# A change to a kernel

A Trainium2 kernel in raw Bass. Each change is traced through the code before it is run; then its result is given, and at the end why.

## The inputs

From the reference program:

~~~python
kernel_name = 'mk_gps_d1_gnn_r8_cc8d86'
~~~

The reference program's inputs, by name, type and shape:

~~~text
x: float32 [1250, 512]
src: int32 [41250]
dst: int32 [41250]
L0_gnn_lin_W: float32 [512, 512]
L0_gnn_lin_b: float32 [512]
L0_gnn_lin_a: float32 [512]
L0_gnn_conv_W1: float32 [2, 512, 512]
L0_gnn_conv_b1: float32 [2, 512]
L0_gnn_conv_a: float32 [2]
L0_gnn_conv_W2: float32 [2, 512, 512]
L0_gnn_conv_b2: float32 [2, 512]
L0_gnn_bn_gamma: float32 [2, 512]
L0_gnn_bn_beta: float32 [2, 512]
L0_mix_w_qkv: float32 [512, 1536]
L0_mix_w_out: float32 [512, 512]
L0_mix_b_out: float32 [512]
L0_mix_ln_scale: float32 [512]
L0_ffn_gfc1_w: float32 [512, 512]
L0_ffn_gfc1_b: float32 [512]
L0_ffn_gfc2_w: float32 [8, 512]
L0_ffn_gfc2_b: float32 [8]
L0_ffn_W1: float32 [256, 512]
L0_ffn_b1: float32 [256]
L0_ffn_W2: float32 [512, 256]
L0_ffn_b2: float32 [512]
L0_ffn_ln_g: float32 [512]
L0_ffn_ln_b: float32 [512]
L0_ffn_tv_W1: float32 [8, 256, 512]
L0_ffn_tv_b1: float32 [8, 256]
L0_ffn_tv_W2: float32 [8, 512, 256]
L0_ffn_tv_b2: float32 [8, 512]
L0_ffn_tv_ln_g: float32 [8, 512]
L0_ffn_tv_ln_b: float32 [8, 512]
~~~

## The kernel

This version passes the check below. Parts that the changes do not touch are left out, as marked.

~~~python
from contextlib import ExitStack
import concourse.bass as bass
from concourse import mybir
F32 = mybir.dt.float32
F16 = mybir.dt.float16
I32 = mybir.dt.int32
ALU = mybir.AluOpType
ACT = mybir.ActivationFunctionType
AX = mybir.AxisListType
N, D, H, F, E, L, EDGES = 1250, 512, 8, 256, 8, 2, 41250
DH = D // H
P = 125
T = N // P
P16 = P // 16 * 16
KB = D // 128
FB = F // 128
CH = 2 * P
J = N // CH
COLS = EDGES // P
WIN = 50
NWIN = N // WIN
NW = P
WC = 16
BAND = 8
SPAN = BAND * T
RUN = 4
KEYS = COLS + WC
WK = T * WIN
OH_S, OH_D = WC * 128, WC * SPAN
OHS = 2 * (OH_S + OH_D)
HT = T // 2
LN_EPS, BN_EPS, LN_MERGE = 1e-5, 1e-5, 0.03
F16_EXACT = 2048.0
LO_TILES = 8
TURN = {"xn": 0, "mix": HT, "bn": HT + 1, "x2": HT + 1 + 2 * L, "out": 2 * HT + 1 + 2 * L}
BN_PARTS = ((0, KB - 1), (KB - 1, KB))
S_X, S_W, S_H, S_K, S_Q, S_M = 16.0, 256.0, 1 / 16, 256.0, 1024.0, 256.0
S_XW = 1 / (S_X * S_W)
COL = {}
# ... lines 40 to 42 left out
NCOL = sum(n for _, n in COL.values())
WEIGHTS = ["lin", "k", "q", "v", "out", "up0", "down0", "up1", "down1", "gate"]
SLOTS = 3
PE_EXPERTS = 4
WINDOWS = {"k": 2, "v": 2, "mix": 1}
USES = {
# ... lines 49 to 57 left out
RING = {"n": 2, "t": 4, "x": 2, "y": 2}
BANKS_FROM = {"q": ("t", "k", 17), "agg0": ("n", "mix", 9), "ffn2": ("t", "ffn1", 9)}
def before(family, phase, who=None, high=False):
    total = 0
    for name, uses, by, hi in USES[family]:
        if name == phase:
            return total
        if (who is None or by == who) and (hi or not high):
            total += uses
    raise KeyError(phase)
def pool_scales(t):
    return t % 2 == 1 and t < T - 2
def entry(family, phase):
    return next(u for u in USES[family] if u[0] == phase)
def first_window(phase):
    at = 0
    for name, per in WINDOWS.items():
        if name == phase:
            return at
        at += per * J
    raise KeyError(phase)
DONE_EARLY = first_window("mix") * WIN // P
def window_list(phase, i, part=0, parts=1):
    n = WINDOWS.get(phase, 0)
    own = range(n * part // parts, n * (part + 1) // parts)
    first = first_window(phase) if n else 0
    return [(n * i + (first + c), (n * i + first + c if isinstance(i, int) else first + c) % 2) for c in own]
assert sum(WINDOWS.values()) * J == NWIN and J == HT
READER = {"lin": ("t", "lin"), "k": ("t", "k"), "q": ("n", "q"), "v": ("n", "v"), "out": ("n", "m"), "up0": ("t", "up0"),
          "down0": ("t", "down0"), "up1": ("t", "up1"), "down1": ("t", "down1"), "gate": ("t", "gate")}
def gps_block(nc, dram):
    with ExitStack() as ctx:
        def sb(name, shape, dt=F32):
            return ctx.enter_context(nc.sbuf_tensor(name, shape, dt))
        def sem(name):
            return ctx.enter_context(nc.semaphore(name))
        ps = ctx.enter_context(nc.psum_tensor("ps", [128, 8, 512], F32))
        def bank(family, slot):
            if family == "t":
                return ps[:, slot, 0:CH]
            return ps[:, {"n": 0, "x": 4, "y": 6}[family] + slot, :]
        x = sb("x", [P, T, D])
        r1 = sb("r1", [128, T * D])
        r2 = sb("r2", [128, T * D])
# ... lines 102 to 105 left out
        def nat32(r):
            return r[0:P].rearrange("p (t c) -> p t c", t=T)
        def nat16(r):
            return r[0:P].bitcast(F16).rearrange("p (h t c) -> p h t c", h=2, t=T)
        def tr32(r):
            return r[:, 0:KB * N].rearrange("p (k n) -> p k n", k=KB)
        def tr16(r, blocks=KB):
            return r[:, 0:blocks * N].bitcast(F16).rearrange("p (h k n) -> p h k n", h=2, k=blocks)
        xn_nat, xn_t = nat32(r5), tr16(r1)
# ... lines 115 to 124 left out
        stage = sb("stage", [128, KB * D])
        wm32 = stage[:, :].rearrange("p (w n) -> p w n", w=2)
        wslot = sb("wslot", [128, SLOTS, 2, KB, D], F16)
# ... lines 128 to 142 left out
        ident = sb("ident", [128, 128])
# ... lines 144 to 164 left out
        std = sb("std", [128, T])
        lin_minus = sb("lin_minus", [128, 2 * KB])
        eps = sb("eps", [128, 3])
        rstd = sb("rstd", [128, T])
# ... lines 169 to 184 left out
        gfc2 = sb("gfc2", [128, KB, E])
        ints = r2[0:P, 0:2 * COLS].bitcast(I32).rearrange("p (a c) -> p a c", a=2)
        heads_i = r2[0:P, 700:700 + COLS].bitcast(I32)
        heads_lt = r2[0:NWIN, 1100:1100 + COLS]
        iota_i = r2[0:P, 1500:1500 + WK + NWIN].bitcast(I32)
        src_tile = r2[0:P, 2200:2200 + COLS]
        first = r2[0:NWIN, 2800:2802]
        lin_neg = r2[:, 3000:3000 + KB * CH].rearrange("p (m n) -> p m n", m=KB)
        first_i = r2[0:NWIN, 2802:2803].bitcast(I32)
        def col(name, i=0, n=1):
            return cols[:, COL[name][0] + i:COL[name][0] + i + n]
        got_edges, got_cols, got_rows, got_w = sem("got_edges"), sem("got_cols"), sem("got_rows"), sem("got_w")
        got_x = [sem(f"got_x{i}") for i in range(HT)]
# ... lines 198 to 202 left out
        def sems(*names):
            return (sem(n) for n in names)
        w_scaled, w_high, w_split = sems("w_scaled", "w_high", "w_split")
        lin_high, lin_low, lin_neg_ready = sems("lin_high", "lin_low", "lin_neg_ready")
        consts, iotas = sems("consts", "iotas")
        dve_step, pool_step = sems("dve_step", "pool_step")
        firsts, firsts_row, window_ready = sems("firsts", "firsts_row", "window_ready")
# ... lines 210 to 213 left out
        var_ready, std_ready, norm_ready, ln_done = sems("var_ready", "std_ready", "norm_ready", "ln_done")
# ... lines 215 to 219 left out
        xb_ready, b2_added, scaled, out_ready, last_ready = sems("xb_ready", "b2_added", "scaled", "out_ready", "last_ready")
        def wait_full(eng, family, phase, i):
            eng.wait_ge(full[family], before(family, phase) + i + 1)
        def wait_high(eng, family, phase, i):
            eng.wait_ge(high[family], before(family, phase, high=True) + i + 1)
        def wait_done(eng, family, phase, n):
            who = entry(family, phase)[2]
            eng.wait_ge(free[family, who], RING[family] + before(family, phase, who) + n)
        def wait_bank(pe, family, phase, i, slot):
            names = [u[0] for u in USES[family]]
            _, _, who, _ = entry(family, phase)
            pe.wait_ge(free[family, who], before(family, phase, who) + i + 1)
            if names.index(phase):
                last, uses, by, _ = USES[family][names.index(phase) - 1]
                if by != who:
                    pe.wait_ge(free[family, by], before(family, last, by) + uses + slot + 1)
            if phase in BANKS_FROM and slot < 2:
                family, last, uses = BANKS_FROM[phase]
                wait_done(pe, family, last, uses + slot)
        def wait_slot(eng, i):
            if i >= SLOTS:
                family, phase = READER[WEIGHTS[i - SLOTS]]
                eng.wait_ge(full[family], before(family, phase) + entry(family, phase)[1])
        def weight(name):
            return wslot[:, WEIGHTS.index(name) % SLOTS]
        def wait_weight(pe, name):
            pe.wait_ge(w_split, WEIGHTS.index(name))
        def quarter(ap, m):
            return ap.rearrange("p (k n) -> p k n", k=KB)[:, :, m * 128:(m + 1) * 128]
        def load_x(queue, pair):
            for lo, hi in ((0, P16), (P16, P)):
                queue.dma_start(x[lo:hi, 2 * pair:2 * pair + 2, :], dram["x"][lo:hi, 2 * pair:2 * pair + 2, :]).then_inc(got_x[pair], 16)
        block = ctx.enter_context(nc.Block())
        @block.sync
        def _(sp):
            load_x(sp, 0)
            sp.dma_start(stage[:, :], dram["w_lin"]).then_inc(got_w, 16)
            load_x(sp, 2)
            sp.dma_start(cols[:, :], dram["cols"]).then_inc(got_cols, 16)
            load_x(sp, 4)
            for lo, hi in ((0, P16), (P16, P)):
                sp.dma_start(ints[lo:hi], dram["edges"][lo:hi]).then_inc(got_edges, 16)
                sp.dma_start(heads_i[lo:hi], dram["heads"][lo:hi]).then_inc(got_edges, 16)
            sp.dma_start(gfc2[:, :, :], dram["gfc2"]).then_inc(got_tvrow, 16)
            for i, name in enumerate(WEIGHTS[1:], 1):
                if i == 1:
                    sp.wait_ge(lin_low, KB)
                else:
                    sp.wait_ge(w_split, i - 1)
                sp.dma_start(stage[:, :], dram["w_" + name]).then_inc(got_w, 16)
                if i == 1:
                    for lo, hi in ((0, P16), (P16, P)):
                        sp.dma_start(rows[lo:hi, 0:2, :], dram["mix_rows"][lo:hi]).then_inc(got_rows, 16)
            sp.wait_ge(mixed, T)
            sp.dma_start(rows[:, :, :], dram["ln_rows"][:, 0:2]).then_inc(got_ln, 16)
            sp.wait_ge(adj_ready, 1)
            sp.dma_start(b2_row, dram["ln_rows"][:, 2]).then_inc(got_ln, 16)
            sp.wait_ge(w_split, len(WEIGHTS) - 1)
            sp.dma_start(stage[:, :], dram["w_ffn"]).then_inc(got_wm, 16)
            sp.wait_ge(full["t"], before("t", "gate"))
            sp.dma_start(tvrow, dram["tv_rows"]).then_inc(got_tvrow, 16)
            for w in range(2):
                sp.dma_start(tv[:, w], dram["tv"][:, w]).then_inc(got_tv, 16)
            for t in range(T):
                if t < T - 1:
                    sp.wait_ge(out_ready, t + 1)
                else:
                    sp.wait_ge(last_ready, 1)
                sp.dma_start(dram["out"][:, t, :], x2_nat[:, t, :]).then_inc(stored, 16)
            sp.wait_ge(stored, 16 * T)
        @block.tensor
        def _(pe):
# ... lines 292 to 298 left out
            def window(w, slot):
                pe.wait_ge(off_ready, w + 1)
                _, at = nc.values_load_multi_w_load_instructions(
                    offsets[0:1, slot, :], engines=[mybir.EngineType.PE], min_val=0, max_val=WK - SPAN,
                    skip_runtime_bounds_check_because="clamped to the window where they are made")
                pe.wait_ge(adj_freed, w + 1)
                nc.tensor.matmul(ps[:, 6 + slot, 0:WK], zeros[:, :], iota_mem[0:1, 0:WK], start=True, stop=False)
                pe.wait_ge(oh_ready, w + 1)
                for c in range(WC):
                    mm_ = nc.tensor.matmul(ps[:, 6 + slot, bass.ds(at[c], SPAN)], oh_s[:, slot, c, :], oh_d[:, slot, c, :],
                                           start=False, stop=(c == WC - 1))
                mm_.then_inc(adj_full, 1)
            def windows(phase, i, part=0, parts=1):
                for w, slot in window_list(phase, i, part, parts):
                    window(w, slot)
            def passes(out, stat_, mov, blocks, start=True, stop=True):
                n = 0
                for b in range(blocks):
                    for hs, hm in ((0, 0), (0, 1), (1, 0)):
                        last = nc.tensor.matmul(out, stat_(hs, b), mov(hm, b), start=start and n == 0,
                                                stop=stop and n == 3 * blocks - 1)
                        n += 1
                return last
            def product(phase, i, slot, w, m, mov, chunk):
                wait_bank(pe, "t", phase, i, slot)
                passes(bank("t", slot), lambda h, b: w[:, h, b, m * 128:(m + 1) * 128],
                       lambda h, b: mov[:, h, b, chunk], KB).then_inc(full["t"], 1)
            def product_chunk(phase, w, mov, j, chunk):
                for m in range(KB):
                    product(phase, KB * j + m, m, w, m, mov, chunk)
            def transposed(phase, w, mov, ready=None, chunks=J):
                with pe.Fori(0, chunks) as j:
                    if ready:
                        ready(j)
                    product_chunk(phase, w, mov, j, bass.ts(j, CH))
            def natural_tile(phase, mov, w, t):
                wait_bank(pe, "n", phase, t, t % 2)
                passes(bank("n", t % 2)[0:P, :], lambda h, b: mov[:, h, b, t * P:(t + 1) * P], lambda h, b: w[:, h, b, :], KB
                       ).then_inc(full["n"], 1)
            def natural(phase, mov, w, blocks=KB, ready=None):
                with pe.Fori(0, HT) as i:
                    if ready:
                        ready(i)
                    for c in range(2):
                        wait_bank(pe, "n", phase, 2 * i + c, c)
                        passes(bank("n", c)[0:P, :], lambda h, b: mov[:, h, b, bass.ts(2 * i + c, P)],
                               lambda h, b: w[:, h, b, :], blocks).then_inc(full["n"], 1)
            def flip_tile_to_t(family, phase, src, t):
                wait_bank(pe, family, phase, t, t % 2)
                for m in range(KB):
                    mm_ = nc.tensor.transpose(bank(family, t % 2)[:, m * P:(m + 1) * P],
                                              src[:, t, m * 128:(m + 1) * 128], ident[0:P, 0:P])
                mm_.then_inc(full[family], 1)
            def flip_tile_to_nat(family, phase, src, t, ready=None):
                wait_bank(pe, family, phase, t, t % 2)
                for m in range(KB):
                    if ready:
                        ready(m)
                    mm_ = nc.tensor.transpose(bank(family, t % 2)[0:P, m * 128:(m + 1) * 128],
                                              src[:, m, t * P:(t + 1) * P], ident[:, :])
                mm_.then_inc(full[family], 1)
            pe.wait_ge(consts, 1)
            for g in range(HT):
                for t in (2 * g, 2 * g + 1):
                    pe.wait_ge(ln_done, t + 1)
                    flip_tile_to_t("x", "xn", xn_nat, t)
                if g:
                    wait_done(pe, "x", "xn", 2 * g)
                    for m in range(KB):
                        pe.wait_ge(lin_low, m + 1)
                        product("lin", KB * (g - 1) + m, m, weight("lin"), m, xn_t, slice((g - 1) * CH, g * CH))
            pe.wait_ge(firsts, 1)
            nc.tensor.matmul(ps[0:1, 7, 0:NWIN], first[:, 1:2], ident[0:NWIN, 0:NWIN], start=True, stop=True).then_inc(firsts_row, 1)
            wait_done(pe, "x", "xn", T)
            product_chunk("lin", weight("lin"), xn_t, J - 1, slice((J - 1) * CH, N))
            wait_weight(pe, "k")
            for j in range(J):
                for m in range(KB):
                    product("k", KB * j + m, m, weight("k"), m, xn_t, slice(j * CH, (j + 1) * CH))
                    if KB * j + m:
                        windows("k", *divmod(KB * j + m - 1, KB), KB)
# ... lines 380 to 405 left out
            def flip_q(t):
                pe.wait_ge(q_soft, t + 1)
                flip_tile_to_t("x", "qt", q_nat, t)
# ... lines 409 to 427 left out
            def low_count(h):
                return lo_a[:, h] if h < LO_TILES else lo_b[:, h - LO_TILES]
            def add_tiles(m, tiles, counts, chunk, start=False, stop=False):
                for h in tiles:
                    for p in range(2):
                        last = nc.tensor.matmul(bank("t", m), gnn_nat[:, p, h, m * 128:(m + 1) * 128], counts(h)[:, chunk],
                                                start=(start and h == 0 and p == 0), stop=(stop and h == tiles[-1] and p == 1))
                return last
            def first_sums(blocks):
                for m in blocks:
                    wait_bank(pe, "t", "agg0", m, m)
                    add_tiles(m, range(T - 1), lambda h: adj[:, h], slice(0, CH), start=True)
# ... lines 440 to 462 left out
                def chunk_sums(j, chunk, tiles):
                    for m in range(KB):
                        if len(tiles) == T:
                            wait_bank(pe, "t", phase, KB * j + m, m)
                        last = add_tiles(m, tiles, lambda h: adj[:, h], chunk, start=True, stop=not general)
                        if general:
                            last = add_tiles(m, range(T), low_count, chunk, stop=True)
                        last.then_inc(full["t"], 1)
# ... lines 471 to 523 left out
            pe.wait_ge(g_vec, 1)
            nc.tensor.matmul(ps[0:P, 7, :], grow[:, :], tvrow[:, 2, :], start=True, stop=True).then_inc(b2_sum, 1)
            pe.wait_ge(got_tv, 32)
            for k in range(PE_EXPERTS):
# ... lines 528 to 535 left out
                    product("ffn1", J * m + j, (J * m + j) % 4, w1m, m, x2_t, slice(j * CH, (j + 1) * CH))
            pe.wait_ge(wm_split, FB + 2)
            natural("ffn2", hid_t, w2m, blocks=FB, ready=lambda i: pe.wait_ge(tmp_free, KB + 2 * KB * J + J + i + 1))
        @block.scalar
        def _(act):
            nc.scalar.preload_act_table(ACT.Sqrt)
            for pair in (1, 3):
                load_x(act, pair)
            def split_weight(name):
                i = WEIGHTS.index(name)
                act.wait_ge(w_scaled, i)
                wait_slot(act, i)
                nc.scalar.activation(wslot[:, i % SLOTS, 0].rearrange("p k n -> p (k n)"), stage[:, :], ACT.Copy
                                     ).then_inc(w_high, 1)
            def windows(phase, i, part=0, parts=1):
                for w, slot in window_list(phase, i, part, parts):
                    act.wait_ge(adj_full, w + 3)
                    nc.scalar.activation(adj[:, :, bass.ts(w, WIN)], ps[0:P, 6 + slot, 0:WK].rearrange("p (d h) -> p h d", h=T),
                                         ACT.Copy, accum_out=adj_sum[:, bass.ds(w, 1)]).then_inc(adj_freed, 1)
            def deviations(lo, hi, turn, rows_=P, scaled=0):
                act.wait_ge(var_ready, turn + 1)
                nc.scalar.activation(std[0:rows_, lo:hi], mv[0:rows_, lo:hi, 1], ACT.Sqrt,
                                     bias=eps[0:rows_, scaled:scaled + 1], scale=S_X ** -2 if scaled == 1 else 1.0
                                     ).then_inc(std_ready, 1)
            def high_tile_nat(family, phase, dst, scale, t, slot):
                wait_full(act, family, phase, t)
                nc.scalar.activation(dst[:, 0, t, :], bank(family, slot)[0:P, :], ACT.Copy, scale=scale
                                     ).then_inc(high[family], 1)
            def normalize(dst, src, t):
                nc.scalar.activation(dst[:, t, :], src[:, t, :], ACT.Identity, bias=shift[0:P, t:t + 1],
                                     scale=rstd[0:P, t:t + 1]).then_inc(ln_done, 1)
            def high_tile_t(phase, dst, t, scale=1.0):
                wait_full(act, "x", phase, t)
                nc.scalar.activation(dst[:, 0, :, t * P:(t + 1) * P],
                                     bank("x", t % 2)[:, 0:KB * P].rearrange("p (k n) -> p k n", k=KB), ACT.Copy,
                                     scale=scale).then_inc(high["x"], 1)
            def high_lin(m):
                act.wait_ge(got_w, 16)
                nc.scalar.activation(quarter(wslot[:, 0, 0].rearrange("p k n -> p (k n)"), m), quarter(stage[:, :], m), ACT.Copy,
                                     scale=S_W).then_inc(lin_high, 1)
            def lin_chunk(j):
                chunk = slice(j * CH, (j + 1) * CH)
                for m in range(KB):
                    wait_full(act, "t", "lin", KB * j + m)
                    if j:
                        act.wait_ge(lin_out, KB * (j - 1) + m + 1)
                    nc.scalar.activation(lin_neg[:, m, :], bank("t", m), ACT.Relu, bias=lin_minus[:, m:m + 1], scale=-S_XW)
                    nc.scalar.activation(gnn_t[:, m, chunk], bank("t", m), ACT.Relu, bias=col("lin_b", m), scale=S_XW
                                         ).then_inc(free["t", "act"], 1)
            act.wait_ge(consts, 1)
            deviations(0, 2, TURN["xn"], scaled=1)
            high_lin(0)
            deviations(2, 4, TURN["xn"] + 1, scaled=1)
            high_tile_t("xn", xn_t, 0)
            high_lin(1)
            high_tile_t("xn", xn_t, 1)
            high_lin(2)
            high_lin(3)
            for g in range(1, HT):
                if g + 1 < HT:
                    deviations(2 * g + 2, 2 * g + 4, TURN["xn"] + g + 1, scaled=1)
                for t in (2 * g, 2 * g + 1):
                    high_tile_t("xn", xn_t, t)
                if g == 1:
                    act.wait_ge(got_cols, 16)
                    act.wait_ge(lin_neg_ready, 1)
                if g == HT - 1:
                    nc.scalar.preload_act_table(ACT.Exp)
                lin_chunk(g - 1)
            lin_chunk(HT - 1)
            split_weight("q")
            with act.Fori(0, J) as j:
                for m in range(KB):
                    windows("k", j, m, KB)
                    if m % 2 == 0:
                        high_tile_nat("x", "x0", gnn_nat, S_X, 2 * j + m // 2, m // 2)
# ... lines 612 to 658 left out
            def prelu(phase, turn, dst, bias):
                def product(i, m):
                    wait_full(act, "t", phase, i + m)
                    act.wait_ge(tmp_free, i + (turn + m + 1))
                    nc.scalar.activation(act_tmp[:, m, :], bank("t", m), ACT.Identity, bias=bias(m), scale=1 / S_W
                                         ).then_inc(free["t", "act"], 1)
                def top(j, m):
                    act.wait_ge(prelu_out, KB * j + (turn + m + 1))
                    nc.scalar.activation(dst[:, 0, m, bass.ts(j, CH)], act_tmp[:, m, :], ACT.Copy).then_inc(hid_high, 1)
                with act.Fori(0, J) as j:
                    for m in range(KB):
                        product(KB * j, m)
                        if m:
                            top(j, m - 1)
                    top(j, KB - 1)
            def hidden(i):
                m, j = divmod(i, J)
                wait_full(act, "t", "ffn1", i)
                act.wait_ge(tmp_free, 2 * KB * J + i + 1)
                for out in (hid_t[:, 0, m, j * CH:(j + 1) * CH], act_tmp[:, i % KB, :]):
                    last = nc.scalar.activation(out, bank("t", i % KB), ACT.Relu, bias=b1m[:, m:m + 1], scale=1 / S_W)
                last.then_inc(free["t", "act"], 1)
            def relu_chunk(layer, chunk, lo=0, hi=KB):
                for m in range(lo, hi):
                    nc.scalar.activation(gnn_t[:, m, chunk], gnn_t[:, m, chunk], ACT.Relu, bias=bn_shift[:, m:m + 1],
                                         scale=bn_scale[:, m:m + 1]).then_inc(layer_out, 1)
            for layer in range(L):
                def high_sums(i, chunk):
                    for m in range(KB):
                        wait_full(act, "t", f"agg{layer}", i + m)
                        nc.scalar.activation(h_t[:, 0, m, chunk], bank("t", m), ACT.Copy, scale=S_H / S_X
                                             ).then_inc(high["t"], 1)
# ... lines 691 to 705 left out
                def down_out(i, m, chunk):
                    wait_full(act, "t", f"down{layer}", i + m)
                    nc.scalar.activation(gnn_t[:, m, chunk], bank("t", m), ACT.Identity,
                                         bias=col("b2", KB * layer + m), scale=1 / (S_W * S_H)).then_inc(free["t", "act"], 1)
# ... lines 710 to 729 left out
            def gate_chunk(j):
                for m in range(KB):
                    wait_full(act, "t", "gate", KB * j + m)
                    nc.scalar.activation(bank("t", m), bank("t", m), ACT.Relu, bias=col("gfc1_b", m), scale=S_XW,
                                         accum_out=gsum[:, m, j:j + 1]).then_inc(free["t", "act"], 1)
# ... lines 735 to 771 left out
        def _(dve):
            steps = [0]
            def then(ins):
                ins.then_inc(dve_step, 1)
                steps[0] += 1
                dve.wait_ge(dve_step, steps[0])
            def first_column(w):
                return dve.value_load(window_at[0:1, w:w + 1], min_val=0, max_val=COLS)
# ... lines 780 to 803 left out
            def low(out, src, hi, scale=1.0):
                if isinstance(scale, float) and scale == 1.0:
                    return nc.vector.tensor_tensor(out, src, hi, ALU.subtract)
                return nc.vector.scalar_tensor_tensor(out, src, scale, hi, ALU.mult, ALU.subtract)
            def low_tile_nat(family, phase, dst, scale, t, slot):
                wait_high(dve, family, phase, t)
                low(dst[:, 1, t, :], bank(family, slot)[0:P, :], dst[:, 0, t, :], scale).then_inc(free[family, "dve"], 1)
            def aggregate(lo, hi):
                for t_ in range(lo, hi):
                    last = nc.vector.bn_aggr(mv[0:P, t_, :], stat[0:P, 6 * t_:6 * t_ + 6])
                last.then_inc(var_ready, 1)
            def normalizer(lo, hi, turn):
                dve.wait_ge(std_ready, turn + 1)
                then(nc.vector.reciprocal(rstd[0:P, lo:hi], std[0:P, lo:hi]))
                nc.vector.scalar_tensor_tensor(shift[0:P, lo:hi], mv[0:P, lo:hi, 0], -1.0, rstd[0:P, lo:hi], ALU.mult,
                                               ALU.mult).then_inc(norm_ready, 1)
            def pair_statistics(src, g):
                for t in (2 * g, 2 * g + 1):
                    last = nc.vector.bn_stats(stat[0:P, 6 * t:6 * t + 6], src[:, t, :])
                then(last)
                aggregate(2 * g, 2 * g + 2)
            def low_tile_t(phase, dst, t, scale=1.0):
                wait_high(dve, "x", phase, t)
                tile = slice(t * P, (t + 1) * P)
                low(dst[:, 1, :, tile], bank("x", t % 2)[:, 0:KB * P].rearrange("p (k n) -> p k n", k=KB), dst[:, 0, :, tile],
                    scale).then_inc(free["x", "dve"], 1)
            def high_weight(name):
                i = WEIGHTS.index(name)
                dve.wait_ge(w_scaled, i)
                wait_slot(dve, i)
                nc.vector.tensor_copy(wslot[:, i % SLOTS, 0].rearrange("p k n -> p (k n)"), stage[:, :]).then_inc(w_high, 1)
            def deviation_of(g):
                dve.wait_ge(got_x[g], 32)
                pair_statistics(x, g)
                dve.wait_ge(std_ready, TURN["xn"] + g + 1)
                nc.vector.reciprocal(rstd[0:P, 2 * g:2 * g + 2], std[0:P, 2 * g:2 * g + 2]).then_inc(norm_ready, 1)
            def low_lin(m):
                dve.wait_ge(lin_high, m + 1)
                low(quarter(wslot[:, 0, 1].rearrange("p k n -> p (k n)"), m), quarter(stage[:, :], m),
                    quarter(wslot[:, 0, 0].rearrange("p k n -> p (k n)"), m), S_W).then_inc(lin_low, 1)
            def lin_chunk(j):
                chunk = slice(j * CH, (j + 1) * CH)
                for m in range(KB):
                    wait_done(dve, "t", "lin", KB * j + m + 1)
                    nc.vector.scalar_tensor_tensor(gnn_t[:, m, chunk], lin_neg[:, m, :], lin_minus[:, KB + m:KB + m + 1],
                                                   gnn_t[:, m, chunk], ALU.mult, ALU.add).then_inc(lin_out, 1)
            deviation_of(0)
            deviation_of(1)
            low_lin(0)
            low_tile_t("xn", xn_t, 0)
            low_lin(1)
            low_tile_t("xn", xn_t, 1)
            low_lin(2)
            low_lin(3)
            dve.wait_ge(got_cols, 16)
            nc.vector.tensor_scalar(lin_minus[:, :], cols[:, COL["lin_b"][0]:COL["lin_a"][0] + KB], -1.0, None, ALU.mult
                                    ).then_inc(lin_neg_ready, 1)
            dve.wait_ge(lin_neg_ready, 1)
            deviation_of(2)
            low_tile_t("xn", xn_t, 2)
            low_tile_t("xn", xn_t, 3)
            deviation_of(3)
            lin_chunk(0)
            low_tile_t("xn", xn_t, 4)
            low_tile_t("xn", xn_t, 5)
            deviation_of(4)
            lin_chunk(1)
            low_tile_t("xn", xn_t, 6)
            low_tile_t("xn", xn_t, 7)
            high_weight("k")
            def prelu(phase, base, src, neg, alpha, done):
                with dve.Fori(0, J) as j:
                    for m in range(0, KB, 2):
                        for q in (m, m + 1):
                            wait_done(dve, "t", phase, KB * j + q + 1)
                            nc.vector.tensor_scalar(neg[:, q, :], src(q, j), 0.0, alpha(q), ALU.min, ALU.mult
                                                    ).then_inc(dve_step, 1)
                        for q in (m, m + 1):
                            dve.wait_ge(dve_step, KB * j + (base + q + 1))
                            nc.vector.scalar_tensor_tensor(src(q, j), src(q, j), 0.0, neg[:, q, :], ALU.max, ALU.add
                                                           ).then_inc(done, 1)
                steps[0] += KB * J
            dve.wait_ge(got_edges, 64)
            then(nc.vector.tensor_scalar(src_tile, ints[:, 0, :], float(P), None, ALU.is_ge))
            for h in range(2, T):
                then(nc.vector.scalar_tensor_tensor(src_tile, ints[:, 0, :], float(P * h), src_tile, ALU.is_ge, ALU.add))
            dve.wait_ge(iotas, 1)
            nc.vector.scalar_tensor_tensor(keys[:, 0:COLS], ints[:, 1, :], float(T), src_tile, ALU.mult, ALU.add)
            nc.vector.scalar_tensor_tensor(sources[:, 0:COLS, :], src_tile.unsqueeze(2).to_broadcast([P, COLS, RUN]), -float(P),
                                           ints[:, 0, :].unsqueeze(2).to_broadcast([P, COLS, RUN]), ALU.mult, ALU.add)
            lin_chunk(2)
            low_tile_t("xn", xn_t, 8)
            low_tile_t("xn", xn_t, 9)
            nc.vector.tensor_copy(iota_mem[:, 0:WK], iota_i[:, 0:WK])
            nc.vector.tensor_copy(win_key[:, :], iota_i[:, WK:])
            nc.vector.tensor_scalar(heads[:, 0:COLS], heads_i, float(T), None, ALU.mult)
            then(nc.vector.tensor_copy(first[:, 0:1], first_i))
            then(nc.vector.tensor_scalar(heads_lt, heads[0:NWIN, 0:COLS], first[:, 0:1], None, ALU.is_lt, ALU.add, accum_out=first[:, 1:2]))
            nc.vector.tensor_scalar(first[:, 1:2], first[:, 1:2], -1.0, 0.0, ALU.add, ALU.max).then_inc(firsts, 1)
            lin_chunk(3)
            dve.wait_ge(firsts_row, 1)
            nc.vector.tensor_copy(window_at[:, :], ps[0:1, 7, 0:NWIN]).then_inc(window_ready, 1)
            dve.wait_ge(window_ready, 1)
            column.append(first_column(0))
# ... lines 908 to 916 left out
            wait_done(dve, "t", "k", 20)
            nc.vector.tensor_reduce(kneg[:, :], kmax[:, :, :], AX.X, ALU.max, negate=True).then_inc(k_max, 1)
            def heads_of(ap):
                return ap.rearrange("p (h d) -> p h d", h=H)
            def per_head(ap):
                return ap.unsqueeze(2).to_broadcast([P, H, DH])
            for i in range(HT + 1):
# ... lines 924 to 930 left out
                for t_ in (2 * i, 2 * i + 1) if i < HT else ():
                    dve.wait_ge(q_exp, t_ + 1)
                    then(nc.vector.tensor_reduce(qsum[:, t_, :], heads_of(q_nat[:, t_, :]), AX.X, ALU.add))
                    nc.vector.reciprocal(qsum[:, t_, :], qsum[:, t_, :]).then_inc(q_rec, 1)
            for t in range(T):
                windows("v", t // 2, t % 2, 2)
                low_tile_nat("n", "v", v_nat, 1 / S_W, t, t % 2)
            dve.wait_ge(k_exp, KB)
            nc.vector.reciprocal(krec[:, :], ksum[:, :]).then_inc(k_max, 1)
            dve.wait_ge(k_max, 2)
            for b in range(2):
# ... lines 942 to 953 left out
            def add_self(lo, hi):
                for h in range(lo, hi):
                    diagonal = adj[:, h, h * P:(h + 1) * P]
                    last = nc.vector.tensor_tensor(diagonal, diagonal, ident[0:P, 0:P], ALU.add)
                return last
# ... lines 959 to 1010 left out
                def mix_statistics(m):
                    tiles = range(m * T // KB, (m + 1) * T // KB)
                    for t in tiles:
                        ins = nc.vector.bn_stats(stat[0:P, 6 * t:6 * t + 6], mix_nat[:, t, :])
                    if m == KB - 1:
                        then(ins)
                def low_sums(i, chunk, between=lambda m: None):
                    for m in range(KB):
                        wait_high(dve, "t", f"agg{layer}", i + m)
                        low(h_t[:, 1, m, chunk], bank("t", m), h_t[:, 0, m, chunk], S_H / S_X).then_inc(free["t", "dve"], 1)
                        between(m)
# ... lines 1022 to 1092 left out
            def merge(total, task, experts=E):
                halves = [(total[:, k:k + n], lambda e, k=k, n=n: task(e)[:, k:k + n])
                          for n in [total.shape[1] // 2] for k in (0, n)]
                for e in range(experts):
                    for h, (out, part) in enumerate(halves):
                        if e:
                            dve.wait_ge(merged, half_done[0] + 2 * e + h - 1)
                        nc.vector.scalar_tensor_tensor(out, part(e), gcol[:, e:e + 1], out, ALU.mult, ALU.add).then_inc(merged, 1)
                half_done[0] += 2 * experts
                dve.wait_ge(merged, half_done[0])
            def w1_part(ap, part):
                return ap.rearrange("p (k f) -> p k f", k=KB)[:, :, part * 128:(part + 1) * 128]
# ... lines 1105 to 1118 left out
            def rows_of(ap):
                return ap.rearrange("p (k n) -> p k n", k=2)
# ... lines 1121 to 1130 left out
            for g in range(HT + 1):
                if g < HT:
                    for t in (2 * g, 2 * g + 1):
                        wait_full(dve, "n", "ffn2", t)
                        dve.wait_ge(b2_added, t + 1)
                        nc.vector.scalar_tensor_tensor(x2_nat[:, t, :], bank("n", t % 2)[0:P, :], S_XW * S_X, x2_nat[:, t, :],
                                                       ALU.mult, ALU.add).then_inc(free["n", "dve"], 1)
                    wait_done(dve, "n", "ffn2", 2 * g + 2)
                    pair_statistics(x2_nat, g)
                if g:
                    for t in (2 * g - 2, 2 * g - 1):
                        if not pool_scales(t):
                            dve.wait_ge(ln_done, 3 * T + t + 1)
                            nc.vector.tensor_tensor(x2_nat[:, t, :], x2_nat[:, t, :], rows[:, 0, :], ALU.mult).then_inc(scaled, 1)
                if g < HT:
                    normalizer(2 * g, 2 * g + 2, TURN["out"] + g)
            dve.wait_ge(scaled, sum(not pool_scales(t) for t in range(T)))
            dve.wait_ge(xb_ready, T)
            nc.vector.tensor_tensor(x2_nat[:, T - 1, :], x2_nat[:, T - 1, :], x[:, T - 1, :], ALU.add).then_inc(last_ready, 1)
        @block.gpsimd
        def _(pool):
            steps = [0]
            def then(ins):
                ins.then_inc(pool_step, 1)
                steps[0] += 1
                pool.wait_ge(pool_step, steps[0])
# ... lines 1157 to 1169 left out
            nc.gpsimd.iota(first_i, pattern=[[0, 1]], base=0, channel_multiplier=WK).then_inc(iotas, 1)
            def normalize(g):
                pool.wait_ge(norm_ready, TURN["xn"] + g + 1)
                for t in (2 * g, 2 * g + 1):
                    nc.gpsimd.tensor_scalar(xn_nat[:, t, :], x[:, t, :], mv[0:P, t, 0:1], rstd[0:P, t:t + 1], ALU.subtract, ALU.mult
                                            ).then_inc(ln_done, 1)
            def split_weight(name):
                i = WEIGHTS.index(name)
                pool.wait_ge(got_w, 16 * (i + 1))
                nc.gpsimd.tensor_scalar(stage[:, :], stage[:, :], S_W, 1.0, ALU.mult, ALU.mult).then_inc(w_scaled, 1)
                pool.wait_ge(w_high, i)
                nc.gpsimd.tensor_tensor(wslot[:, i % SLOTS, 1].rearrange("p k n -> p (k n)"), stage[:, :],
                                        wslot[:, i % SLOTS, 0].rearrange("p k n -> p (k n)"), ALU.subtract).then_inc(w_split, 1)
            for g in range(HT):
                normalize(g)
            nc.gpsimd.memset(ctx16[:, :, :, :], 0.0).then_inc(consts, 1)
            for name in ("k", "q", "v"):
                split_weight(name)
            with pool.Fori(0, T) as t_:
                pool.wait_ge(q_rec, t_ + 1)
                tile = q_nat[:, bass.ds(t_, 1), :].rearrange("p o (h d) -> p (o h) d", h=H)
                nc.gpsimd.tensor_tensor(tile, tile, qsum[:, bass.ds(t_, 1), :].rearrange("p o h -> p (o h)").unsqueeze(2)
                                        .to_broadcast([P, H, DH]), ALU.mult).then_inc(q_soft, 1)
            for name in ("out", "up0", "down0"):
                split_weight(name)
            base = steps[0]
            with pool.Fori(0, T) as t_:
                pool.wait_ge(ln_done, T + t_ + 1)
                tile = mix_nat[:, t_, :]
                nc.gpsimd.tensor_tensor(tile, tile, rows[:, 1, :], ALU.mult).then_inc(pool_step, 1)
                pool.wait_ge(pool_step, t_ + (base + 1))
                nc.gpsimd.tensor_tensor(x[:, t_, :], x[:, t_, :], tile, ALU.add).then_inc(mixed, 1)
            steps[0] += T
            def low_prelu(layer):
                with pool.Fori(0, J) as j:
                    for m in range(KB):
                        pool.wait_ge(hid_high, KB * j + (KB * J * layer + m + 1))
                        nc.gpsimd.tensor_tensor(a_t[:, 1, m, bass.ts(j, CH)], act_tmp[:, m, :], a_t[:, 0, m, bass.ts(j, CH)],
                                                ALU.subtract).then_inc(tmp_free, 1)
# ... lines 1209 to 1215 left out
            def add_ln_b(t):
                nc.gpsimd.tensor_tensor(x[:, t, :], x[:, t, :], rows[:, 1, :], ALU.add).then_inc(xb_ready, 1)
            def add_b2(t):
                nc.gpsimd.tensor_tensor(x2_nat[:, t, :], x2_nat[:, t, :], b2_row, ALU.add).then_inc(b2_added, 1)
            def low_hidden(i):
                m, j = divmod(i, J)
                chunk = slice(j * CH, (j + 1) * CH)
                wait_done(pool, "t", "ffn1", i + 1)
                nc.gpsimd.tensor_tensor(hid_t[:, 1, m, chunk], act_tmp[:, i % KB, :], hid_t[:, 0, m, chunk], ALU.subtract
                                        ).then_inc(tmp_free, 1)
# ... lines 1226 to 1244 left out
def kernel(**inputs):
# ... lines 1246 to 1248 left out
    def arr(name):
        return np.asarray(inputs[name])
    def blocks(w):
        return np.ascontiguousarray(w.reshape(-1, 128, w.shape[-1]).transpose(1, 0, 2).reshape(128, -1))
    def columns(v):
        return v.reshape(-1, 128).T
    def spread(v, n):
        return np.broadcast_to(v, (n,) + v.shape)
# ... lines 1257 to 1284 left out
    dram = {n: nc.dram_tensor("in_" + n, a.shape, mybir.dt.from_np(a.dtype), kind="ExternalInput").ap()
            for n, a in arrays.items()}
    dram["out"] = nc.dram_tensor("out_0", (P, T, D), F32, kind="ExternalOutput").ap()
# ... lines 1288 to 1291 left out
~~~

## The check

Each version is built for the chip and then run in the instruction-level simulator with its race detector on. The run must end, and the outputs must be finite and agree with the reference within bounds. A version can fail by a data race, a semaphore race, a deadlock, NaN or inf, wrong values, a read of memory that it has not written, or a refusal by the build. The simulator fills memory that was never written with NaN and refuses most reads of bytes that still belong to an earlier tile.

## Change 1, to the kernel above

~~~diff
--- before.py
+++ after.py
@@ -12,6 +12,7 @@
 P = 125
 T = N // P
 P16 = P // 16 * 16
+POOL_NORM = 2
 KB = D // 128
 FB = F // 128
 CH = 2 * P
@@ -188,6 +189,7 @@
         heads_lt = r2[0:NWIN, 1100:1100 + COLS]
         iota_i = r2[0:P, 1500:1500 + WK + NWIN].bitcast(I32)
         src_tile = r2[0:P, 2200:2200 + COLS]
+        tile_i = r2[0:P, 4100:4100 + COLS].bitcast(I32)
         first = r2[0:NWIN, 2800:2802]
         lin_neg = r2[:, 3000:3000 + KB * CH].rearrange("p (m n) -> p m n", m=KB)
         first_i = r2[0:NWIN, 2802:2803].bitcast(I32)
@@ -254,8 +256,10 @@
         def _(sp):
             load_x(sp, 0)
             sp.dma_start(stage[:, :], dram["w_lin"]).then_inc(got_w, 16)
+            load_x(sp, 1)
             load_x(sp, 2)
             sp.dma_start(cols[:, :], dram["cols"]).then_inc(got_cols, 16)
+            load_x(sp, 3)
             load_x(sp, 4)
             for lo, hi in ((0, P16), (P16, P)):
                 sp.dma_start(ints[lo:hi], dram["edges"][lo:hi]).then_inc(got_edges, 16)
@@ -358,19 +362,22 @@
                                               src[:, m, t * P:(t + 1) * P], ident[:, :])
                 mm_.then_inc(full[family], 1)
             pe.wait_ge(consts, 1)
-            for g in range(HT):
+            def flip_pair(g):
                 for t in (2 * g, 2 * g + 1):
                     pe.wait_ge(ln_done, t + 1)
                     flip_tile_to_t("x", "xn", xn_nat, t)
-                if g:
-                    wait_done(pe, "x", "xn", 2 * g)
-                    for m in range(KB):
-                        pe.wait_ge(lin_low, m + 1)
-                        product("lin", KB * (g - 1) + m, m, weight("lin"), m, xn_t, slice((g - 1) * CH, g * CH))
-            pe.wait_ge(firsts, 1)
-            nc.tensor.matmul(ps[0:1, 7, 0:NWIN], first[:, 1:2], ident[0:NWIN, 0:NWIN], start=True, stop=True).then_inc(firsts_row, 1)
-            wait_done(pe, "x", "xn", T)
-            product_chunk("lin", weight("lin"), xn_t, J - 1, slice((J - 1) * CH, N))
+            flip_pair(0)
+            for j in range(J):
+                wait_done(pe, "x", "xn", 2 * j + 2)
+                for m in range(KB):
+                    pe.wait_ge(lin_low, m + 1)
+                    product("lin", KB * j + m, m, weight("lin"), m, xn_t, slice(j * CH, (j + 1) * CH))
+                    if m == 2 and j + 1 < J:
+                        flip_pair(j + 1)
+                    if m == 2 and j + 1 == J:
+                        pe.wait_ge(firsts, 1)
+                        nc.tensor.matmul(ps[0:1, 7, 0:NWIN], first[:, 1:2], ident[0:NWIN, 0:NWIN], start=True, stop=True
+                                         ).then_inc(firsts_row, 1)
             wait_weight(pe, "k")
             for j in range(J):
                 for m in range(KB):
@@ -539,8 +546,6 @@
         @block.scalar
         def _(act):
             nc.scalar.preload_act_table(ACT.Sqrt)
-            for pair in (1, 3):
-                load_x(act, pair)
             def split_weight(name):
                 i = WEIGHTS.index(name)
                 act.wait_ge(w_scaled, i)
@@ -573,36 +578,39 @@
                 act.wait_ge(got_w, 16)
                 nc.scalar.activation(quarter(wslot[:, 0, 0].rearrange("p k n -> p (k n)"), m), quarter(stage[:, :], m), ACT.Copy,
                                      scale=S_W).then_inc(lin_high, 1)
-            def lin_chunk(j):
+            def lin_blocks(j, blocks):
                 chunk = slice(j * CH, (j + 1) * CH)
-                for m in range(KB):
+                for m in blocks:
                     wait_full(act, "t", "lin", KB * j + m)
                     if j:
                         act.wait_ge(lin_out, KB * (j - 1) + m + 1)
                     nc.scalar.activation(lin_neg[:, m, :], bank("t", m), ACT.Relu, bias=lin_minus[:, m:m + 1], scale=-S_XW)
                     nc.scalar.activation(gnn_t[:, m, chunk], bank("t", m), ACT.Relu, bias=col("lin_b", m), scale=S_XW
                                          ).then_inc(free["t", "act"], 1)
+            def normalize_pair(g):
+                act.wait_ge(norm_ready, TURN["xn"] + g + 1)
+                for t in (2 * g, 2 * g + 1):
+                    normalize(xn_nat, x, t)
             act.wait_ge(consts, 1)
             deviations(0, 2, TURN["xn"], scaled=1)
-            high_lin(0)
+            normalize_pair(0)
+            for t in range(2):
+                high_tile_t("xn", xn_t, t)
+            for m in range(1, KB):
+                high_lin(m)
             deviations(2, 4, TURN["xn"] + 1, scaled=1)
-            high_tile_t("xn", xn_t, 0)
-            high_lin(1)
-            high_tile_t("xn", xn_t, 1)
-            high_lin(2)
-            high_lin(3)
-            for g in range(1, HT):
-                if g + 1 < HT:
-                    deviations(2 * g + 2, 2 * g + 4, TURN["xn"] + g + 1, scaled=1)
-                for t in (2 * g, 2 * g + 1):
-                    high_tile_t("xn", xn_t, t)
-                if g == 1:
-                    act.wait_ge(got_cols, 16)
-                    act.wait_ge(lin_neg_ready, 1)
-                if g == HT - 1:
+            normalize_pair(1)
+            act.wait_ge(lin_neg_ready, 1)
+            for j in range(J):
+                lin_blocks(j, (0, 1))
+                if j + 2 < HT:
+                    deviations(2 * j + 4, 2 * j + 6, TURN["xn"] + j + 2, scaled=1)
+                if j + 1 < HT:
+                    for t in (2 * j + 2, 2 * j + 3):
+                        high_tile_t("xn", xn_t, t)
+                lin_blocks(j, (2, 3))
+                if j == J - 2:
                     nc.scalar.preload_act_table(ACT.Exp)
-                lin_chunk(g - 1)
-            lin_chunk(HT - 1)
             split_weight("q")
             with act.Fori(0, J) as j:
                 for m in range(KB):
@@ -835,10 +843,22 @@
             def deviation_of(g):
                 dve.wait_ge(got_x[g], 32)
                 pair_statistics(x, g)
-                dve.wait_ge(std_ready, TURN["xn"] + g + 1)
-                nc.vector.reciprocal(rstd[0:P, 2 * g:2 * g + 2], std[0:P, 2 * g:2 * g + 2]).then_inc(norm_ready, 1)
+            def reciprocal_of(g):
+                if g < POOL_NORM:
+                    normalizer(2 * g, 2 * g + 2, TURN["xn"] + g)
+                else:
+                    dve.wait_ge(std_ready, TURN["xn"] + g + 1)
+                    nc.vector.reciprocal(rstd[0:P, 2 * g:2 * g + 2], std[0:P, 2 * g:2 * g + 2]).then_inc(norm_ready, 1)
+            def high_lin(m):
+                dve.wait_ge(got_w, 16)
+                then(nc.vector.tensor_scalar(quarter(wslot[:, 0, 0].rearrange("p k n -> p (k n)"), m), quarter(stage[:, :], m),
+                                             S_W, None, ALU.mult))
+            def low_pair(g):
+                for t in (2 * g, 2 * g + 1):
+                    low_tile_t("xn", xn_t, t)
             def low_lin(m):
-                dve.wait_ge(lin_high, m + 1)
+                if m:
+                    dve.wait_ge(lin_high, m)
                 low(quarter(wslot[:, 0, 1].rearrange("p k n -> p (k n)"), m), quarter(stage[:, :], m),
                     quarter(wslot[:, 0, 0].rearrange("p k n -> p (k n)"), m), S_W).then_inc(lin_low, 1)
             def lin_chunk(j):
@@ -848,11 +868,13 @@
                     nc.vector.scalar_tensor_tensor(gnn_t[:, m, chunk], lin_neg[:, m, :], lin_minus[:, KB + m:KB + m + 1],
                                                    gnn_t[:, m, chunk], ALU.mult, ALU.add).then_inc(lin_out, 1)
             deviation_of(0)
+            reciprocal_of(0)
+            high_lin(0)
+            low_lin(0)
+            low_pair(0)
             deviation_of(1)
-            low_lin(0)
-            low_tile_t("xn", xn_t, 0)
             low_lin(1)
-            low_tile_t("xn", xn_t, 1)
+            reciprocal_of(1)
             low_lin(2)
             low_lin(3)
             dve.wait_ge(got_cols, 16)
@@ -860,17 +882,16 @@
                                     ).then_inc(lin_neg_ready, 1)
             dve.wait_ge(lin_neg_ready, 1)
             deviation_of(2)
-            low_tile_t("xn", xn_t, 2)
-            low_tile_t("xn", xn_t, 3)
+            low_pair(1)
+            reciprocal_of(2)
             deviation_of(3)
             lin_chunk(0)
-            low_tile_t("xn", xn_t, 4)
-            low_tile_t("xn", xn_t, 5)
+            reciprocal_of(3)
+            low_pair(2)
             deviation_of(4)
             lin_chunk(1)
-            low_tile_t("xn", xn_t, 6)
-            low_tile_t("xn", xn_t, 7)
-            high_weight("k")
+            reciprocal_of(4)
+            low_pair(3)
             def prelu(phase, base, src, neg, alpha, done):
                 with dve.Fori(0, J) as j:
                     for m in range(0, KB, 2):
@@ -884,16 +905,16 @@
                                                            ).then_inc(done, 1)
                 steps[0] += KB * J
             dve.wait_ge(got_edges, 64)
-            then(nc.vector.tensor_scalar(src_tile, ints[:, 0, :], float(P), None, ALU.is_ge))
-            for h in range(2, T):
-                then(nc.vector.scalar_tensor_tensor(src_tile, ints[:, 0, :], float(P * h), src_tile, ALU.is_ge, ALU.add))
+            then(nc.vector.tensor_scalar(tile_i, ints[:, 0, :], 1 / P, -0.496, ALU.mult, ALU.add))
+            then(nc.vector.scalar_tensor_tensor(src_tile, tile_i, -float(P), ints[:, 0, :], ALU.mult, ALU.add))
+            then(nc.vector.scalar_tensor_tensor(src_tile, src_tile, float(P), tile_i, ALU.is_ge, ALU.add))
             dve.wait_ge(iotas, 1)
             nc.vector.scalar_tensor_tensor(keys[:, 0:COLS], ints[:, 1, :], float(T), src_tile, ALU.mult, ALU.add)
             nc.vector.scalar_tensor_tensor(sources[:, 0:COLS, :], src_tile.unsqueeze(2).to_broadcast([P, COLS, RUN]), -float(P),
                                            ints[:, 0, :].unsqueeze(2).to_broadcast([P, COLS, RUN]), ALU.mult, ALU.add)
             lin_chunk(2)
-            low_tile_t("xn", xn_t, 8)
-            low_tile_t("xn", xn_t, 9)
+            low_pair(4)
+            high_weight("k")
             nc.vector.tensor_copy(iota_mem[:, 0:WK], iota_i[:, 0:WK])
             nc.vector.tensor_copy(win_key[:, :], iota_i[:, WK:])
             nc.vector.tensor_scalar(heads[:, 0:COLS], heads_i, float(T), None, ALU.mult)
@@ -1180,7 +1201,7 @@
                 pool.wait_ge(w_high, i)
                 nc.gpsimd.tensor_tensor(wslot[:, i % SLOTS, 1].rearrange("p k n -> p (k n)"), stage[:, :],
                                         wslot[:, i % SLOTS, 0].rearrange("p k n -> p (k n)"), ALU.subtract).then_inc(w_split, 1)
-            for g in range(HT):
+            for g in range(POOL_NORM, HT):
                 normalize(g)
             nc.gpsimd.memset(ctx16[:, :, :, :], 0.0).then_inc(consts, 1)
             for name in ("k", "q", "v"):
~~~

### Trace

1. Hunks in order:
 - A constant `POOL_NORM = 2`.
 - A view `tile_i` at r2 columns 4100:4430.
 - The SP queue takes over `load_x` of pairs 1 and 3.
 - PE: `flip_pair(g)` and a reordered lin loop over x banks 4-5, t banks 0-3 and ps bank 7.
 - ACT: both `load_x` calls go, `lin_blocks` replaces `lin_chunk`, `normalize_pair` is new, `high_lin(0)` and the `got_cols` wait go.
 - DVE: `deviation_of` is split from `reciprocal_of`, `high_lin(0)` is new, `low_lin` waits on `lin_high` m, `high_weight("k")` moves later, and the tile number is computed by division.
 - Pool normalizes only pairs 2 to 4.

2. Loads. Each pair still gets two DMAs of 16 on its own `got_x[pair]`, and DVE waits for 32. SP issues them with no wait in front. The ACT queue held nothing else that depended on them.

3. ACT now reads `x`, `shift` and `rstd` directly. DVE waits `got_x[g]` 32, takes statistics, waits `std_ready` g+1, runs `then(reciprocal)`, and then the `shift` instruction increments `norm_ready`. ACT waits `norm_ready` g+1. The reciprocal had completed before `shift` was issued, so both operands and the x data are covered. `rstd` carries S_X through `scale=S_X ** -2`; `x*rstd - mean*rstd` equals Pool's `(x-mean)*rstd`. Values agree up to fp32 rounding.

4. Question: does `ln_done` now mix increments from two engines? ACT gives 1 to 4, Pool 5 to 10. Pool's first waits `norm_ready` 3, made by `reciprocal_of(2)`. On DVE that follows `low_pair(1)`, which waits `high["x"]` for tiles 2 and 3. ACT makes those after `wait_full` on x, and PE flipped tile 3 only after `ln_done` 4. The chain is ACT, PE, ACT, DVE, Pool, so no Pool increment can stand in for an ACT one. Later ACT normalizations wait on statistics of data downstream of all ten.

5. lin weight quarters. DVE `high_lin(0)` waits `got_w` 16 and ends in `then`, so `low_lin(0)` sees it. ACT makes m=1,2,3 with `lin_high` 1,2,3; `low_lin(m)` waits m: 1,2,3. All match. SP overwrites `stage` only at `lin_low` 4, after every read of it, and the next `got_w` increment is behind that too. Quarters are disjoint columns. The DVE form writes SBUF fp16 with one immediate, which is legal and gives the same scaled value.

6. Deadlock, first trip.
 - ACT: deviations 0, normalize 0-1, high tiles 0-1, high_lin 1-3, deviations 1, normalize 2-3, wait `lin_neg_ready`.
 - DVE: statistics 0, reciprocal 0, lin quarter 0, `low_pair(0)`, statistics 1, `low_lin(1)`, reciprocal 1, `low_lin(2)`, `low_lin(3)`, lin_minus. Every wait points to an earlier ACT item; deviations 1 needs `var_ready` 2, given before `low_lin(1)`.
 - PE: flips 0,1, waits tiles 0-1 done, products 0,1,2, then flips 2,3 with `ln_done` 4 available from ACT, then product 3.
 - ACT j=0: blocks 0,1, deviations 2 (statistics 2 precede `low_pair(1)` on DVE), high tiles 2,3, blocks 2,3. It goes through.

7. Middle trip, j=2. PE waits x tiles 0-5 done (`low_pair(2)`). ACT blocks 0,1 wait `lin_out` 5 and 6 from `lin_chunk(1)`, which DVE runs before `reciprocal_of(4)`. ACT deviations 4 waits `var_ready` 5, from `deviation_of(4)` before `lin_chunk(1)`. `reciprocal_of(4)` then waits `std_ready` 5. PE flips tiles 6,7 after m=2; they need Pool's `ln_done` 8, from `norm_ready` 4, given by `reciprocal_of(3)` earlier. ACT high tiles 6,7 feed `low_pair(3)`. No cycle.

8. Last trips. At j=3 ACT blocks 0,1 wait `lin_out` 9,10 from `lin_chunk(2)`, which precedes `low_pair(4)`. Flips 8,9 need `ln_done` 10, which needs `norm_ready` 5. `preload_act_table(ACT.Exp)` falls after the last Sqrt, at j=2. At j=4 PE products 0,1,2 wait for banks freed by ACT j=3. Then PE waits `firsts`, which DVE gives before `lin_chunk(3)` and after `low_pair(4)`, so it does not need PE's product 19. ACT j=4 waits `lin_out` 13 on `lin_chunk(3)`, which needs only j=3 blocks. Progress holds. Bank 7 has no other user yet, since windows start later on PE.

9. `high_weight("k")` is moved after `low_pair(4)`. It waits `w_scaled` 1; Pool gets there after normalize(4) and `got_w` 32, the latter behind `lin_low` 4. Neither needs anything DVE does after `low_pair(4)`. ACT's q split waits `w_scaled` 2, and Pool reaches that only after `w_high` 1, so the increments of `w_high` stay ordered.

10. Removed `got_cols` wait on ACT. Its first read of `cols` is in `lin_blocks`, after `lin_neg_ready`, which DVE increments after waiting `got_cols` 16. Covered by transitivity.

11. Chunk overlap. ACT writes xn_t columns of tiles 2,3 while PE reads columns 0-249 for product 3; tiles 2,3 are columns 250-499. Disjoint. `lin_neg` reuse keeps its `lin_out` wait per block, and x banks keep `wait_bank`.

12. Division. For src = 125h+r, src/125 - 0.496 is h + r/125 - 0.496, from h-0.496 to h+0.496. Nearest rounding gives h; the remainder r is below 125 and adds 0. Truncation toward zero gives h-1 for small r with h>0; the remainder is then r+125, at least 125, and adds 1. At h=0 truncation gives 0. At 1249: 9.992-0.496=9.496, giving 9, remainder 124. Both conversions give h, so the conversion rule does not matter. Each step is a `then`, so reads follow writes.

13. Does `tile_i` overlap live data? `lin_neg` ends at 4000, `src_tile` at 2530, iotas at 2025, `first` near 2803; r2 has 5120 columns. The whole of r2 is scratch at this time among printed views; unseen aliases cannot be judged. Partition start is 0 for all operands, so there is no quadrant difference.

14. Counters. The `dve_step` total changes through `steps`, which follows each `then`; prelu takes its base as an argument, with the calls left out. `norm_ready`, `std_ready` and `var_ready` still total 5 at the end, matching `TURN["mix"] = HT`. `lin_high` has no other printed user.

15. Weighing: no fault was found. The riskiest new thing is `ln_done` incremented by ACT and Pool, closed by `low_pair(1)` standing before `reciprocal_of(2)`. Next is the int32 rounding, closed by the `is_ge` correction. The version is expected to pass; the remaining risk is in unseen aliases of r2 and r5.

Verdict before the run: it passes the check (chance of passing: 87 in 100).

### Result

The version passed the check. It also gave the right result on a Trainium2 chip.

## Why change 1 passed

A near version failed with a semaphore race:

~~~text
SemaphoreRace: Activation (I-7760) increments semaphore 133:lin_high from 1 to 2 and is not ordered after DVE (I-8817)'s wait for it >= 1, which can be met by DVE (I-8815) (incremented it to 1) and also by this update: on hardware the wait may pass after either.
~~~

From that version to this one:

~~~diff
--- before.py
+++ after.py
@@ -852,11 +852,12 @@
             def high_lin(m):
                 dve.wait_ge(got_w, 16)
-                nc.vector.tensor_scalar(quarter(wslot[:, 0, 0].rearrange("p k n -> p (k n)"), m), quarter(stage[:, :], m),
-                                        S_W, None, ALU.mult).then_inc(lin_high, 1)
+                then(nc.vector.tensor_scalar(quarter(wslot[:, 0, 0].rearrange("p k n -> p (k n)"), m), quarter(stage[:, :], m),
+                                             S_W, None, ALU.mult))
             def low_pair(g):
                 for t in (2 * g, 2 * g + 1):
                     low_tile_t("xn", xn_t, t)
             def low_lin(m):
-                dve.wait_ge(lin_high, m + 1)
+                if m:
+                    dve.wait_ge(lin_high, m)
                 low(quarter(wslot[:, 0, 1].rearrange("p k n -> p (k n)"), m), quarter(stage[:, :], m),
                     quarter(wslot[:, 0, 0].rearrange("p k n -> p (k n)"), m), S_W).then_inc(lin_low, 1)
@@ -891,5 +892,4 @@
             lin_chunk(1)
             reciprocal_of(4)
-            high_weight("k")
             low_pair(3)
             def prelu(phase, base, src, neg, alpha, done):
@@ -915,4 +915,5 @@
             lin_chunk(2)
             low_pair(4)
+            high_weight("k")
             nc.vector.tensor_copy(iota_mem[:, 0:WK], iota_i[:, 0:WK])
             nc.vector.tensor_copy(win_key[:, :], iota_i[:, WK:])
~~~

The weakest place is the split of the `w_lin` high halves over two engines. DVE now makes quarter 0 and ACT makes quarters 1 to 3. ACT's `high_lin(m)` waits only for `got_w` 16, and nothing before it on ACT waits for DVE's quarter 0.

In the near version DVE's quarter 0 also incremented `lin_high`, and `low_lin(0)` waited for 1. The message names that pair. DVE (I-8815) could meet the wait, and so could an Activation increment (I-7760) that is not ordered after it. The wait could therefore pass on ACT's quarter while quarter 0 was unfinished.

Here quarter 0 sits inside `then(...)`, so it is counted on `dve_step` and DVE waits for it at once. Only ACT increments `lin_high`, in its own program order. `if m: dve.wait_ge(lin_high, m)` then asks for 1, 2 and 3, which ACT's quarters 1, 2 and 3 give. The deciding rule is the message's: an increment that a wait does not count but that could also meet it must be ordered after that wait or after the increments that it counts.

`ln_done` also has two incrementers and stays legal. Pool starts at `norm_ready` 3. `reciprocal_of(2)` gives that after `low_pair(1)`, which depends on PE having passed `ln_done` 4.

The trace in hindsight. The forecast was right. Step 5 decided it: "ACT makes m=1,2,3 with `lin_high` 1,2,3; `low_lin(m)` waits m", with quarter 0 closed by `then`. That is the exact place where the near version raced. Step 4 closed the sister case on `ln_done` by a chain through PE, ACT and DVE.



Steps 13 and 14 left aliases of r2 and the left-out prelu calls open. The pass settles both for the simulator, and the correct chip result agrees. Step 12 does not depend on the int32 conversion rule, since nearest and truncation both give h after the `is_ge` correction.

To carry over. When part of a loop's work moves to a second engine, check whether both engines still increment one semaphore. If they do, look for a dependency chain that orders the second engine's increments after each earlier wait or after the increments which that wait counts, or see that each engine's part is counted on its own semaphore.
